# A change to a kernel

A Trainium2 kernel in raw Bass. Each change is traced through the code before it is run; then its result is given, and at the end why.

## The inputs

From the reference program:

~~~python
kernel_name = 'mk_cond_seq_d4_seqx_r8_6bc75e'
~~~

The reference program's inputs, by name, type and shape:

~~~text
x: float32 [16, 128, 128]
cond_1024: float32 [16, 128]
mask_BxSxSx11_ik0: int32 [16, 128, 128, 11]
mask_Bx1xSxS_ff0: float32 [16, 1, 128, 128]
L0_cond_ln_g: float32 [128]
L0_cond_ln_b: float32 [128]
L0_cond_Wg: float32 [128, 128]
L0_cond_bg: float32 [128]
L0_cond_Wb: float32 [128, 128]
L0_cond_bb: float32 [128]
L0_cond_Wqkv: float32 [384, 128]
L0_cond_bqkv: float32 [384]
L0_cond_Wp: float32 [128, 128]
L0_cond_bp: float32 [128]
L0_cond_W1: float32 [512, 128]
L0_cond_b1: float32 [512]
L0_cond_W2: float32 [128, 512]
L0_cond_b2: float32 [128]
L1_cond_W_self: float32 [128, 256]
L1_cond_b_self: float32 [128]
L1_cond_w_bias: float32 [11]
L1_cond_b_bias: float32 []
L1_cond_Wq: float32 [2, 128, 128]
L1_cond_bq: float32 [2, 128]
L1_cond_Wk: float32 [2, 128, 128]
L1_cond_bk: float32 [2, 128]
L1_cond_Wout: float32 [2, 16, 8, 128]
L1_cond_bout: float32 [2, 128]
L2_cond_ln_w: float32 [128]
L2_cond_ln_b: float32 [128]
L2_cond_cond_w: float32 [128, 256]
L2_cond_cond_b: float32 [256]
L2_cond_proj_in_w: float32 [128, 4096]
L2_cond_attn_proj_w: float32 [1024, 128]
L2_cond_attn_proj_b: float32 [128]
L2_cond_ff_proj_w: float32 [512, 128]
L2_cond_ff_proj_b: float32 [128]
L3_cond_w_proj: float32 [256, 128]
L3_cond_b_proj: float32 [256]
L3_cond_rms_weight: float32 [128]
~~~

## The kernel

This version passes the check below. Parts that the changes do not touch are left out, as marked.

~~~python
from contextlib import ExitStack
import concourse.bass as bass
from concourse import mybir
F32 = mybir.dt.float32
F32R = mybir.dt.float32r
BF16 = mybir.dt.bfloat16
I32 = mybir.dt.int32
ALU = mybir.AluOpType
ACT = mybir.ActivationFunctionType
AX = mybir.AxisListType.X
NB, S, D = 16, 128, 128
# ... lines 12 to 17 stand in the diff
NC0 = H0 // G
NG, NL = 20, 11
HC = 6
NC1 = 3
H1P = HC * NC1
GM = 4
# ... lines 24 to 27 left out
EPS = 1e-5
NEG = -9000000000000000.0
BIG_ROUND = 12582912.0
# ... lines 31 to 41 left out
BC_COLS, BC_N = columns(("bv0", D), ("bp0", D), ("b_self", D), ("bout", 2 * D), ("attn_b", D), ("ff_b", D),
                        ("w_bias", NL), ("b_bias", 1))
COL_COLS, COL_N = columns(("bq1", 2), ("bk1", 2), ("part_q", 1), ("part_k", 1))
CST_COLS, CST_N = columns(("ident", P), ("bd_k", H0 * NG), ("bd_v", NC1 * HC * HD0), ("cos", ROT), ("sin", ROT), ("sel4", NC0), ("sel8", H2 // 2))
def need(engine, sem, value):
    if isinstance(value, int) and value <= 0:
        return
    engine.wait_ge(sem, value)
def slots(engine, slot, first, last, total):
    for t in range(first):
        slot(t, t % 2)
    with engine.Fori(first // 2, last // 2) as i:
        for u in range(2):
            slot(2 * i + u, u)
    for t in range(last, total):
        slot(t, t % 2)
def one(b):
    return slice(b, b + 1) if isinstance(b, int) else bass.ds(b, 1)
def live(b):
    return not isinstance(b, int) or 0 <= b < NB
def build(nc, x, cond_t, cond_r, w0, bias_qk0, w1, wc, rows, bc, cols, cst_d, adj, w2, attn_w, ff_w, mask, mask_t, out,
          upto=3, dump=None):
    ctx = ExitStack()
    with ctx:
        def sb(name, shape, dt=F32, where=ctx):
            return where.enter_context(nc.sbuf_tensor(name, shape, dt))
        def sem(name):
            return ctx.enter_context(nc.semaphore(name))
        bank = [ctx.enter_context(nc.psum_tensor(f"bank{i}", [P, 512], F32)) for i in range(8)]
        X = sb("X", [P, NB, D])
        bc_sb = sb("bc_sb", [P, BC_N])
        cols_sb = sb("cols_sb", [P, COL_N])
        cst_sb = sb("cst_sb", [P, CST_N])
        carrier = sb("carrier", [P, 1])
        identB = sb("identB", [P, P], BF16)
        sel0 = sb("sel0", [P, NC0, P], BF16)
        eps_c = sb("eps_c", [P, 1])
        neg_half = sb("neg_half", [P, NB])
        AB0T = sb("AB0T", [P, 2, NB])
        AB2T = sb("AB2T", [P, 2, NB])
# ... lines 82 to 90 left out
        def cst(name):
            a, b = CST_COLS[name]
            return cst_sb[:, a:b]
        ident = cst("ident")
# ... lines 95 to 102 left out
        sel12 = sb("sel12", [3 * NC0, NC0, S], BF16, l0)
        mean0 = sb("mean0", [P, NB, 2], F32, l0)
        rstd0 = sb("rstd0", [P, NB], F32, l0)
# ... lines 106 to 140 left out
        cabs = sb("cabs", [NB, D], F32, raw)
        wabs = sb("wabs", [P, 2 * D], F32, raw)
        onesP = sb("onesP", [P, P], F32, raw)
        sb2 = sb("sb2", [NB, 2 * D], F32, raw)
        R2 = sb("R2", [NB, 2 * D], F32, raw)
        R3 = sb("R3", [NB, 2 * D], F32, raw)
        emb3 = sb("emb3", [NB, 2 * D], F32, raw)
        cq = sb("cq", [NB, D], F32, raw)
        cq_s = sb("cq_s", [NB, 3], F32, raw)
        wq = sb("wq", [P, 2 * D], F32, raw)
        wq_s = sb("wq_s", [P, 3], F32, raw)
        cqT = sb("cqT", [P, NB], F32, raw)
        condT = sb("condT", [P, NB], F32, raw)
        condR = sb("condR", [NB, D], F32, raw)
# ... lines 155 to 158 left out
        st_all = sb("st_all", [P, NB, 6], F32, raw)
        raw.close()
        Bc = sb("Bc", [P, NB, 2, NG], F32, l1)
        xs = sb("xs", [P, D], F32, l1)
# ... lines 163 to 173 left out
        VW = sb("VW", [HC * NG, 2, 2, H1P, HD0 + 1], F32, l1)
        aff = sb("aff", [P, 2, H0 * NG], F32, l1)
        mx1 = sb("mx1", [P, 2, H0], F32, l1)
        ex1 = sb("ex1", [P, 2, H1P * NG], F32, l1)
        exT = sb("exT", [HC * NG, 2, NC1 * S], F32, l1)
# ... lines 179 to 225 left out
        scr3 = nc.dram_tensor("scr3", (NB, 2 * D), F32, kind="Internal").ap()
# ... lines 227 to 230 left out
        def row(name):
            a, b = ROW_COLS[name]
            return rows_sb[:, a:b]
        def w0c(name):
            a, b = W0_COLS[name]
            return w0_sb[:, a:b]
        def wcc(name):
# ... lines 238 to 244 stand in the diff
        s_gb0, s_R0, s_R0T, s_AB0T = sem("s_gb0"), sem("s_R0"), sem("s_R0T"), sem("s_AB0T")
        s_st, s_mean0, s_ve, s_rstd0 = sem("s_st"), sem("s_mean0"), sem("s_ve"), sem("s_rstd0")
        s_bq = sem("s_bq")
        d_out = sem("d_out")
        s_qp, s_qpr, d_scr1, d_qp = sem("s_qp"), sem("s_qpr"), sem("d_scr1"), sem("d_qp")
        d_adj = sem("d_adj")
        d_w2, d_wo, d_mask, d_scr3, d_ab3 = sem("d_w2"), sem("d_wo"), sem("d_mask"), sem("d_scr3"), sem("d_ab3")
        s_act = sem("s_act")
        s_q = sem("s_q")
        s_p = sem("s_p")
        s_cqT, s_R2, s_R2T, s_R3 = sem("s_cqT"), sem("s_R2"), sem("s_R2T"), sem("s_R3")
# ... lines 256 to 273 left out
        a_at = sem("a_at")
# ... lines 275 to 278 left out
        a_h1 = sem("a_h1")
# ... lines 280 to 292 left out
        b_xs = sem("b_xs")
        b_rs = sem("b_rs")
        b_nz = sem("b_nz")
        b_cp = sem("b_cp")
        b_xT = sem("b_xT")
        b_xTs = sem("b_xTs")
        b_sf = sem("b_sf")
        b_self = sem("b_self")
        b_sT = sem("b_sT")
        b_sTs = sem("b_sTs")
# ... lines 303 to 312 left out
        b_ex = sem("b_ex")
        b_eT = sem("b_eT")
        b_eTs = sem("b_eTs")
        b_PV = sem("b_PV")
# ... lines 317 to 367 left out
        def _(sp):
            sp.dma_start(condT[:, :], cond_t).then_inc(d_cond, 16)
# ... lines 370 to 383 stand in the diff
            sp.wait_ge(s_R0, 3)
            sp.dma_start(scr0, R0[:, :]).then_inc(d_scr0, 16)
            sp.wait_ge(d_scr0, 16)
            sp.dma_start(AB0[:, :, :], scr0.rearrange("(o b) d -> o b d", o=1).to_broadcast([P, NB, 2 * D]))\
                .then_inc(d_ab0, 16)
            sp.dma_start(w1_sb[:, :], w1).then_inc(d_w1, 16)
# ... lines 390 to 398 left out
            sp.dma_start(QP1[:, :, :], scr1.rearrange("(o b) d -> o b d", o=1).to_broadcast([P, NB, D]))\
                .then_inc(d_qp, 16)
            if upto == 0:
# ... lines 402 to 415 stand in the diff
                    .then_inc(d_ab3, 16)
                sp.dma_start(maskN[:, :, :], mask.rearrange("b q k -> q b k")).then_inc(d_mask, 16)
                sp.dma_start(maskT[:, :, :], mask_t.rearrange("b k q -> k b q")).then_inc(d_mask, 16)
                sp.wait_ge(c_out, 1)
                if upto == 2:
                    sp.wait_ge(c_out, NB)
                    sp.dma_start(out.rearrange("b t d -> t b d"), X[:, :, :]).then_inc(d_out, 16)
                    sp.wait_ge(d_out, 16)
                else:
                    with sp.Fori(0, NB) as b:
                        sp.wait_ge(c_out, b + 1)
                        sp.dma_start(out[bass.ds(b, 1), :, :].rearrange("b t d -> t b d"), X[:, bass.ds(b, 1), :])\
                            .then_inc(d_out, 16)
                    sp.wait_ge(d_out, 16 * NB)
            if upto == 1:
                sp.wait_ge(b_x2, NB)
                sp.dma_start(out.rearrange("b t d -> t b d"), X[:, :, :]).then_inc(d_out, 16)
                sp.wait_ge(d_out, 16)
        @block.tensor
        def _(pe):
            def busy(n, into):
                for _ in range(n):
                    pe.matmul(into[:, :], identB[:, :], sel0[:, :, :].rearrange("p c s -> p (c s)"), start=True,
                              stop=True)
            pe.wait_ge(d_cond, 64)
            pe.matmul(bank[7][0:NB, 0:2 * D], condT[:, :], wcc("gb"), start=True, stop=True).then_inc(s_gb0, 1)
            pe.matmul(bank[5][0:NB, 0:D], condT[:, :], wcc("self_q"), start=True, stop=True).then_inc(s_qp, 1)
# ... lines 443 to 449 stand in the diff
            pe.wait_ge(s_one, 1)
            pe.wait_ge(s_q, 1)
            pe.matmul(bank[3][:, 0:1], onesP[:, :], wq_s[:, 0:1], start=True, stop=True).then_inc(s_p, 1)
            pe.wait_ge(s_const, 7)
            pe.wait_ge(s_idr, 1)
            pe.wait_ge(d_w0, 32)
            pe.wait_ge(d_bqk, 48)
            pe.wait_ge(s_AB0T, 1)
            def l0_slot(t, u):
                g, f, e = t, t - 1, t - 2
                front, att, end = live(g), live(f), live(e)
# ... lines 461 to 463 left out
                def scores(r):
# ... lines 465 to 470 left out
                    for c in range(NC0):
                        w = wide(c)
                        last = pe.matmul(bank[3 + r % 3][:, c * S:w * S], pack[rows_r, v, 0, c, :],
# ... lines 474 to 476 left out
                def scores_t(r):
# ... lines 478 to 482 left out
                    for c in range(NC0):
# ... lines 484 to 486 left out
                        last = pe.matmul(dst[:, c * S:(c + 1) * S], sel0[32 * r:32 * r + 8, c, :], mT0[32 * r:32 * r + 8, :],
                                         start=False, stop=True)
                    last.then_inc(a_ST, 1)
                def values(r):
# ... lines 491 to 494 left out
                    for c in range(NC0):
                        n = G * r + c
                        w = min(n + 4, H0)
                        last = pe.matmul(bank[6][:, n * VW0:w * VW0], P0[:, r % 2, c * S:(c + 1) * S],
# ... lines 499 to 504 left out
                def project(n, c):
                    last = pe.matmul(bank[1 + n][:, c * S:(c + 1) * S], w0c("qk"[n])[:, c * P:(c + 1) * P],
# ... lines 507 to 527 left out
                if end:
                    if isinstance(e, int) and e == 0:
                        pe.wait_ge(d_w1, 16)
# ... lines 531 to 537 left out
                        project(0, c)
                if front:
                    need(pe, a_pack, 2 * g)
                    busy(BUSY, bank[2])
                if att:
                    need(pe, a_nm, 2 * f + 2)
                    need(pe, a_V, min(g + 1, NB) if isinstance(g, int) else g + 1)
                    pe.matmul(bank[7][:, 128:256], nm0[:, :], identB[:, :], start=True, stop=True)\
# ... lines 546 to 549 left out
                if att:
# ... lines 551 to 553 left out
                if att:
# ... lines 555 to 557 left out
                if att:
                    values(0)
                if front:
                    project(1, 3)
# ... lines 562 to 584 stand in the diff
            pe.wait_ge(g_bc, 4)
            for n in range(NB // GM):
                last = pe.transpose(bank[1][:, n * GM * NG:(n + 1) * GM * NG],
                                    vb1[:, GM * n:GM * (n + 1), :].rearrange("p a c -> p (a c)"),
                                    ident[0:GM * NG, 0:GM * NG])
# ... lines 590 to 595 stand in the diff
                def weighted(d):
                    need(pe, b_eTs, 2 * e + 1 + d)
                    if d == 0:
                        need(pe, b_VW, e + 1)
# ... lines 600 to 614 stand in the diff
                        need(pe, b_kbd, 2 * a + 1 + d)
# ... lines 616 to 621 stand in the diff
                    for d in range(2):
                        pe.matmul(bank[1][:, 256 + NG * d:256 + NG * (d + 1)], w1c("k")[:, d * D:(d + 1) * D],
                                  selfT[:, v, 0:NG], start=True, stop=True)
                    for d in range(2):
                        last = pe.matmul(bank[1][:, d * S:(d + 1) * S], w1c("q")[:, d * D:(d + 1) * D],
# ... lines 627 to 648 stand in the diff
                              w1c("out"), start=True, stop=True).then_inc(b_kv, 1)
            slots(pe, l1_slot, 4, NB, NB + 3)
# ... lines 651 to 655 left out
            def l2_slot(t, u):
                g, f, a = t, t - 1, t - 2
                lead, front, att = live(g), live(f), live(a)
                v = 1 - u
                def project(j):
# ... lines 661 to 672 left out
                    if j < 6:
# ... lines 674 to 677 left out
                        last = pe.matmul(dst[:, :], uTl[:, v, :], w2h[:, cs], start=False, stop=True)
                    else:
                        c0 = FF if j == 6 else 0
                        for c in range(FF // P):
                            last = pe.matmul(dst[:, c * S:(c + 1) * S], w_ff[:, c0 + c * P:c0 + (c + 1) * P],
                                             uT2[:, v, :], start=True, stop=True)
                    last.then_inc(c_pj, 1)
                def turn(j):
# ... lines 686 to 690 left out
                    for c in range(4):
                        last = pe.transpose(bank[3][:, c * S:(c + 1) * S], qkt[:, j % 2, c * P:(c + 1) * P], ident)
                    last.then_inc(c_T, 1)
                def rough(r):
# ... lines 695 to 699 left out
                    for c in range(4):
                        last = pe.matmul(bank[7][:, c * S:(c + 1) * S], qkB[h0:h0 + 64, 0, c0 + c, :],
                                         qkB[h0:h0 + 64, 1, c0 + c, :], start=True, stop=True)
                    last.then_inc(c_G, 1)
                def scores_t(r):
# ... lines 705 to 710 left out
                    for c in range(4):
# ... lines 712 to 714 left out
                        last = pe.matmul(dst, sel2[h0:h0 + 24, c0 + c, :], mT2[h0:h0 + 24, :],
# ... lines 716 to 792 left out
                if att:
# ... lines 794 to 797 left out
                    for c in range(FF // P):
                        last = pe.matmul(bank[0][:, 384:512], ffT[:, u, c, :], w_fo[:, c, :], start=False,
# ... lines 800 to 807 left out
            slots(pe, l2_slot, 4, NB, NB + 2)
        @block.vector
        def _(dve):
            dve.wait_ge(s_gb0, 1)
            dve.wait_ge(d_cond, 64)
            dve.tensor_tensor(gb0[:, :], bank[7][0:NB, 0:2 * D], row("gb0"), ALU.add).then_inc(s_R0, 1)
            dve.wait_ge(s_R0, 1)
            dve.tensor_tensor(R0[:, D:2 * D], gb0[:, 0:D], row("ln_b0"), ALU.mult).then_inc(s_R0, 1)
            dve.tensor_tensor(R0[:, 0:D], gb0[:, 0:D], row("ln_g0"), ALU.mult)
            dve.wait_ge(s_R0, 2)
# ... lines 818 to 830 stand in the diff
                dve.tensor_copy(bqk_part[:, n, :], rest).then_inc(s_bq, 1)
                if n < 2:
                    dve.wait_ge(s_bq, 2 * n + 1)
# ... lines 834 to 839 stand in the diff
                instruction.then_inc(s_q, 1)
# ... lines 841 to 852 stand in the diff
                def maxima(r):
# ... lines 854 to 856 left out
                    dve.tensor_reduce(m0[:, r, :], bank[3 + r % 3][:, :].rearrange("p (c k) -> p c k", c=NC0),
                                      AX, ALU.max).then_inc(a_max, 1)
                def packed(n):
                    need(dve, a_rnd, 2 * g + 1 + n)
                    need(dve, a_ST, NC0 * (g - 1))
                    dve.tensor_tensor(pack[:, u, n, :, :].rearrange("p c s -> p (c s)"), bank[1 + n][:, :],
                                      rnd[:, n, :], ALU.subtract).then_inc(a_pack, 1)
# ... lines 864 to 901 left out
                if live(e):
                    need(dve, a_h1, e + 1)
                    dve.bn_stats(st0[:, :], h1[:, u, :]).then_inc(a_bn, 1)
                if live(e):
# ... lines 906 to 908 left out
                    dve.bn_aggr(mv0[:, u, :], st0[:, :]).then_inc(a_bn, 1)
                if live(e):
                    for n, (flt, lab, cnt, vb) in enumerate(((labF0, lab0, cnt0, vb0), (labF1, lab1, cnt1, vb1))):
                        need(dve, g_flt, 2 * e + 1 + n)
                        dve.tensor_reduce(cnt[:, e, :], flt[:, :].rearrange("p (m l) -> p m l", l=NL),
                                          AX, ALU.add).then_inc(g_cnt, 1)
                        need(dve, g_lab, 2 * e + 1 + n)
# ... lines 916 to 924 stand in the diff
                    dve.reciprocal(rc0[:, :], O[:, :, HD0]).then_inc(a_rc, 1)
                    need(dve, a_rc, f + 1)
                    need(dve, a_atT, f)
                    dve.scalar_tensor_tensor(out=at0[:, :].rearrange("p (h d) -> p h d", h=H0), in0=O[:, :, 0:HD0],
# ... lines 929 to 974 stand in the diff
            dve.wait_ge(g_cnt, 2 * NB)
            dve.wait_ge(g_vb, 2 * NB)
            for cnt, vb in ((cnt0, vb0), (cnt1, vb1)):
                dve.tensor_scalar(cnt[:, :, :], cnt[:, :, :], 0.0, NEG, ALU.is_le, ALU.mult).then_inc(g_bc, 1)
# ... lines 979 to 988 left out
            dve.wait_ge(g_bc, 6)
# ... lines 990 to 995 stand in the diff
                def affinity(d):
                    need(dve, b_S, 2 * a + 1 + d)
                    need(dve, b_ex, 2 * a - 1 + d)
                    dve.scalar_tensor_tensor(
                        out=aff[:, d, :].rearrange("p (h m) -> p h m", m=NG),
                        in0=bank[3 + d][:, 0:H0 * NG].rearrange("p (h m) -> p h m", m=NG), scalar=1.0 / HD0 ** 0.5,
                        in1=Bc[:, a, d, :].unsqueeze(1).to_broadcast([P, H0, NG]), op0=ALU.mult, op1=ALU.add)\
                        .then_inc(b_aff, 1)
                def maximum(d):
                    need(dve, b_aff, 2 * a + 1 + d)
# ... lines 1006 to 1014 stand in the diff
                    need(dve, b_xs, g + 1)
                    dve.tensor_reduce(rsum[:, :], xs[:, :], AX, ALU.add).then_inc(b_rs, 1)
                if live(a):
                    maximum(0)
                if live(g):
                    need(dve, b_rs, g + 1)
# ... lines 1021 to 1023 left out
                if live(g):
                    need(dve, b_nz, g + 1)
                    need(dve, b_self, g)
                    dve.scalar_tensor_tensor(out=cpart[:, :], in0=QP1[:, g, :], scalar=nz[:, :], in1=bcv("b_self"),
                                             op0=ALU.mult, op1=ALU.add).then_inc(b_cp, 1)
                if live(a):
                    maximum(1)
                if live(g):
                    need(dve, b_sf, g + 1)
                    need(dve, b_cp, g + 1)
                    need(dve, b_sB, g)
# ... lines 1035 to 1040 stand in the diff
                if live(e):
                    need(dve, b_rc, e + 1)
                    dve.tensor_tensor(on1[:, :, :].rearrange("p e (h d) -> p e h d", h=H0), O[:, :, :, 0:HD0],
                                      rc1[:, :, :].unsqueeze(3).to_broadcast([P, 2, H0, HD0]), ALU.mult)\
# ... lines 1045 to 1050 left out
                if live(f):
                    need(dve, b_kv, f + 1)
                    need(dve, b_PV, 2 * (f - 1))
                    dve.tensor_tensor(VW[:, v, :, :, 0:HD0],
                                      bank[2][0:HC * NG, 0:288].rearrange("p (e h d) -> p e h d", e=2, d=HD0),
                                      cst("bd_v")[0:HC * NG, :].rearrange("p (h d) -> p h d", d=HD0).unsqueeze(1)
                                      .to_broadcast([HC * NG, 2, H1P, HD0]), ALU.mult).then_inc(b_VW, 1)
                if live(e):
# ... lines 1059 to 1065 stand in the diff
            dve.wait_ge(e_l, NB)
            dve.memset(nm2[:, :], 0.0).then_inc(c_const, 1)
            dve.tensor_tensor(bsum2[:, :], bcv("attn_b"), bcv("ff_b"), ALU.add).then_inc(c_const, 1)
            inv_s = 1.41421 / 2.0 ** 0.5
            def l2_slot(t, u):
                g, f, a, e = t, t - 1, t - 2, t - 3
                lead, front, att, tail = live(g), live(f), live(a), live(e)
                v = 1 - u
                def masked(r):
                    need(dve, c_ST, 4 * a + r + 1)
                    need(dve, c_PV, 4 * a + r - 1)
                    dve.tensor_tensor(P2[:, r % 2, :].rearrange("p (h q) -> p h q", h=G),
                                      bank[4 + r % 2][:, :].rearrange("p (h q) -> p h q", h=G),
                                      maskT[:, one(a), :].to_broadcast([P, G, S]), ALU.add).then_inc(c_SM, 1)
# ... lines 1080 to 1089 left out
                def rotate(j):
# ... lines 1091 to 1096 left out
                    for n in range(2):
                        x0, x1 = (1 - n) * ROT // 2, n * ROT // 2
                        last = dve.tensor_tensor(rsin[:, :, x1:x1 + ROT // 2], src[:, :, x0:x0 + ROT // 2],
# ... lines 1100 to 1198 left out
                if front:
# ... lines 1200 to 1216 left out
                    dve.tensor_tensor(mr2[:, 1, :, :], mr2[:, 0, :, :], parts[:, :, 8:16], ALU.subtract)\
# ... lines 1218 to 1220 left out
                if tail:
                    need(dve, c_y, e + 1)
                    dve.tensor_tensor(X[:, e, :], y3[:, :], AB3[:, e, D:2 * D], ALU.add).then_inc(c_out, 1)
            slots(dve, l2_slot, 4, NB, NB + 3)
        @block.scalar
        def _(act):
            act.wait_ge(d_cond, 64)
# ... lines 1228 to 1239 stand in the diff
                    need(act, a_ST, NC0 * f + r + 1)
                    need(act, a_PV, NC0 * f + r - 1)
                    act.activation(P0[:, r % 2, :], bank[3 + (r + 1) % 3][:, :], ACT.Exp).then_inc(a_P, 1)
                def rounded(n):
# ... lines 1244 to 1246 left out
                    act.activation(rnd[:, n, :], bank[1 + n][:, :], ACT.Copy, scale=cols_sb[:, c0:c0 + 1])\
# ... lines 1248 to 1278 left out
            slots(act, l0_slot, 4, NB - 2, NB + 2)
            if upto < 1:
                return
            def l1_slot(t, u):
                g, f, a, e = t, t - 1, t - 2, t - 3
                v = 1 - u
                def exps(d):
                    need(act, b_sub, 2 * a + 1 + d)
                    need(act, b_eT, 2 * a - 1 + d)
                    act.activation(ex1[:, d, 0:H0 * NG], aff[:, d, :], ACT.Exp).then_inc(b_ex, 1)
                if live(g):
# ... lines 1290 to 1295 stand in the diff
                    need(act, b_kbd, 2 * f)
                    for d in range(2):
                        c0 = COL_COLS["bk1"][0] + d
                        act.activation(kT1[:, d, :], bank[1][:, 256 + NG * d:256 + NG * (d + 1)], ACT.Identity,
                                       bias=cols_sb[:, c0:c0 + 1]).then_inc(b_kT, 1)
                    for d in range(2):
# ... lines 1302 to 1312 stand in the diff
                if live(g):
                    cs = bass.ds(g * W2P, W2P)
                    act.activation(w2h[:, cs], w2raw[:, cs], ACT.Copy).then_inc(e_h, 1)
                    need(act, b_sT, g + 1)
                    need(act, b_q, g - 1)
                    act.activation(selfT[:, u, :], bank[0][:, 256:384], ACT.Copy).then_inc(b_sTs, 1)
                    act.activation(selfR[:, u, :, :],
                                   bank[0][:, 256:256 + NG].unsqueeze(1).to_broadcast([P, HC, NG]), ACT.Copy)\
                        .then_inc(b_sTs, 1)
            act.wait_ge(d_w2, 16)
            slots(act, l1_slot, 4, NB, NB + 3)
# ... lines 1324 to 1327 left out
            def l2_slot(t, u):
                g, f, a, e = t, t - 1, t - 2, t - 3
                lead, front, att, tail = live(g), live(f), live(a), live(e)
# ... lines 1331 to 1397 left out
                if att:
                    results(1)
                    need(act, c_tab, a)
                    act.activation(tab[:, :], eps_c[:, :], ACT.Exp).then_inc(c_tab, 1)
                if front:
                    need(act, c_mT, f + 1)
                    need(act, c_ST, 4 * f)
                    act.activation(mT2[:, :], bank[7][:, 0:128], ACT.Copy).then_inc(c_mTs, 1)
            slots(act, l2_slot, 4, NB, NB + 3)
        @block.gpsimd
        def _(pool):
            pool.memset(onesP[:, :], 1.0).then_inc(s_one, 1)
            pool.memset(eps_c[:, :], EPS).then_inc(s_const, 1)
            pool.memset(neg_half[:, :], -0.5).then_inc(s_const, 1)
            pool.memset(nm0[:, :], 0.0).then_inc(s_const, 1)
            for n in range(2):
# ... lines 1414 to 1429 stand in the diff
                if live(e):
                    need(pool, a_h1, e)
                    pool.tensor_tensor(xb0[:, :], X[:, e, :], bcv("bp0"), ALU.add).then_inc(a_xb, 1)
                if live(e):
                    for n, (flt, lab, parts, m) in enumerate(((labF0, lab0, P, NG), (labF1, lab1, GM * NG, GN))):
                        need(pool, g_flt, 2 * e + 1 + n)
                        need(pool, g_vb, 2 * e - 1 + n)
                        pool.tensor_tensor(lab[:, :].rearrange("p (m l) -> p m l", l=NL),
                                           flt[:, :].rearrange("p (m l) -> p m l", l=NL),
                                           w_lab[0:parts, :].unsqueeze(1).to_broadcast([parts, m, NL]),
                                           ALU.mult).then_inc(g_lab, 1)
                if live(e):
                    need(pool, a_bn, 2 * e + 2)
                    pool.tensor_tensor(ve0[:, :], mv0[:, u, 1:2], eps_c[:, :], ALU.add).then_inc(a_ve, 1)
# ... lines 1444 to 1458 left out
            def l1_slot(t, u):
# ... lines 1460 to 1491 left out
            def l2_slot(t, u):
                g, f, a, e = t, t - 1, t - 2, t - 3
                lead, front, att, tail = live(g), live(f), live(a), live(e)
# ... lines 1495 to 1530 left out
    (wq, bq), (wk, bk), (wv, bv) = (per_head(t) for t in range(3))
# ... lines 1532 to 1546 left out
    bc = np.concatenate([placed(bv).reshape(-1)] + [g[k].reshape(-1) for k in (
        "L0_cond_bp", "L1_cond_b_self", "L1_cond_bout", "L2_cond_attn_proj_b", "L2_cond_ff_proj_b",
        "L1_cond_w_bias", "L1_cond_b_bias")])[None]
    part = np.arange(P) % 32 // HD0
    part_q, part_k = np.array([0, 1, 0, 1], np.float32)[part], np.array([0, 0, 1, 1], np.float32)[part]
    cols = np.stack([*g["L1_cond_bq"], *g["L1_cond_bk"], part_q, part_k], axis=1)
# ... lines 1553 to 1557 left out
    cst = np.concatenate([np.eye(P, dtype=np.float32), bd_k, np.tile(bd_v, (1, NC1)), cos, cos, -sin, sin,
                          (np.arange(P)[:, None] % NC0 == np.arange(NC0)[None]).astype(np.float32),
                          (np.arange(P)[:, None] % 8 == np.arange(8)[None]).astype(np.float32)], axis=1)
# ... lines 1561 to 1582 left out
~~~

## The check

Each version is built for the chip and then run in the instruction-level simulator with its race detector on. The run must end, and the outputs must be finite and agree with the reference within bounds. A version can fail by a data race, a semaphore race, a deadlock, NaN or inf, wrong values, a read of memory that it has not written, or a refusal by the build. The simulator fills memory that was never written with NaN and refuses most reads of bytes that still belong to an earlier tile.

## Change 1, to the kernel above

~~~diff
--- before.py
+++ after.py
@@ -12,6 +12,7 @@
 P = 128
 H0, HD0 = 16, 8
 WARM = 12
+FILL = 4
 BUSY = 4
 VW0 = 32
 G = 4
@@ -238,7 +239,7 @@
             a, b = WC_COLS[name]
             return wc_sb[:, a:b]
         d_x = [sem(f"d_x{n}") for n in range(4)]
-        d_cond, d_w0, d_bc, d_w1 = sem("d_cond"), sem("d_w0"), sem("d_bc"), sem("d_w1")
+        d_cond, d_cst, d_w0, d_bc, d_w1 = sem("d_cond"), sem("d_cst"), sem("d_w0"), sem("d_bc"), sem("d_w1")
         d_scr0, d_ab0, d_bqk = sem("d_scr0"), sem("d_ab0"), sem("d_bqk")
         s_const = sem("s_const")
         s_idr = sem("s_idr")
@@ -370,14 +371,15 @@
             sp.dma_start(condR[:, :], cond_r).then_inc(d_cond, 16)
             sp.dma_start(wc_sb[:, :], wc).then_inc(d_cond, 16)
             sp.dma_start(rows_sb[:, :], rows.to_broadcast([NB, ROW_N])).then_inc(d_cond, 16)
-            sp.dma_start(cst_sb[:, :], cst_d).then_inc(d_bc, 16)
+            sp.dma_start(cst_sb[:, :], cst_d).then_inc(d_cst, 16)
             sp.dma_start(w0_sb[:, :], w0).then_inc(d_w0, 16)
             sp.dma_start(bqk_raw[:, :], bias_qk0).then_inc(d_w0, 16)
             x_tok = x.rearrange("b t d -> t b d")
             for n in range(4):
                 sp.dma_start(X[:, 4 * n:4 * n + 4, :], x_tok[:, 4 * n:4 * n + 4, :]).then_inc(d_x[n], 16)
-            sp.dma_start(bc_sb[:, :], bc.to_broadcast([P, BC_N])).then_inc(d_bc, 16)
-            sp.dma_start(cols_sb[:, :], cols).then_inc(d_bc, 16)
+                if n == 0:
+                    sp.dma_start(bc_sb[:, :], bc.to_broadcast([P, BC_N])).then_inc(d_bc, 16)
+                    sp.dma_start(cols_sb[:, :], cols).then_inc(d_bc, 16)
             sp.wait_ge(s_bq, 5)
             for n in range(3):
                 sp.dma_start(bqk[NC0 * n:NC0 * (n + 1), :], bqk_part[:, n, :]).then_inc(d_bqk, 16)
@@ -402,14 +404,14 @@
                 sp.wait_ge(a_x1, NB)
                 sp.dma_start(out.rearrange("b t d -> t b d"), X[:, :, :]).then_inc(d_out, 16)
                 sp.wait_ge(d_out, 16)
-            sp.wait_ge(s_R3, 2)
-            sp.dma_start(scr3, R3[:, :]).then_inc(d_scr3, 16)
-            sp.wait_ge(d_scr3, 16)
             n2 = 3 * H2 * HD2
             sp.dma_start(w2raw[:, :], w2[:, 0:n2]).then_inc(d_w2, 16)
             sp.dma_start(w_ff[:, :], w2[:, n2:n2 + 2 * FF]).then_inc(d_wo, 16)
             sp.dma_start(w_at[:, :, :], attn_w.rearrange("(c p) n -> p c n", p=P)).then_inc(d_wo, 16)
             sp.dma_start(w_fo[:, :, :], ff_w.rearrange("(c p) n -> p c n", p=P)).then_inc(d_wo, 16)
+            sp.wait_ge(s_R3, 2)
+            sp.dma_start(scr3, R3[:, :]).then_inc(d_scr3, 16)
+            sp.wait_ge(d_scr3, 16)
             if upto >= 2:
                 sp.wait_ge(b_x2, NB)
                 sp.dma_start(AB3[:, :, :], scr3.rearrange("(o b) d -> o b d", o=1).to_broadcast([P, NB, 2 * D]))\
@@ -443,7 +445,7 @@
             pe.wait_ge(s_act, 1)
             pe.matmul(bank[4][0:NB, 0:2 * D], siluT[:, :], wcc("sb"), start=True, stop=True).then_inc(s_p, 1)
             pe.wait_ge(s_R0, 3)
-            pe.wait_ge(d_bc, 48)
+            pe.wait_ge(d_cst, 16)
             for n in range(2):
                 last = pe.transpose(bank[6][:, n * NB:(n + 1) * NB], R0[:, n * D:(n + 1) * D], ident[0:NB, 0:NB])
             last.then_inc(s_R0T, 1)
@@ -562,23 +564,29 @@
                 if att:
                     scores_t(2)
                     values(1)
+                    if isinstance(g, int) and g == 2:
+                        pe.wait_ge(a_h1, 1)
+                        pe.wait_ge(s_q, 16)
+                        pe.wait_ge(s_R2, 3)
+                        pe.transpose(bank[0][:, 0:NB], cq[:, :], ident[0:NB, 0:NB]).then_inc(s_p, 1)
+                        for n in range(2):
+                            last = pe.transpose(bank[0][:, (n + 1) * NB:(n + 2) * NB], R2[:, n * D:(n + 1) * D],
+                                                ident[0:NB, 0:NB])
+                        last.then_inc(s_R2T, 1)
+                    if isinstance(g, int) and g == 3:
+                        pe.wait_ge(a_h1, 2)
+                        pe.matmul(bank[0][0:NB, 0:2 * D], cqT[:, :], wq[:, :], start=True, stop=True).then_inc(s_p, 1)
                     scores_t(3)
                     values(2)
                     values(3)
                 if isinstance(g, int) and g == 0:
-                    second_setup()
-            def second_setup():
-                pe.wait_ge(s_q, 16)
-                pe.transpose(bank[5][:, 0:NB], cq[:, :], ident[0:NB, 0:NB]).then_inc(s_p, 1)
-                pe.wait_ge(s_R2, 3)
-                for n in range(2):
-                    last = pe.transpose(bank[4][:, n * NB:(n + 1) * NB], R2[:, n * D:(n + 1) * D], ident[0:NB, 0:NB])
-                last.then_inc(s_R2T, 1)
-                pe.wait_ge(s_cqT, 1)
-                pe.matmul(bank[3][0:NB, 0:2 * D], cqT[:, :], wq[:, :], start=True, stop=True).then_inc(s_p, 1)
-                busy(WARM, bank[6])
-                pe.wait_ge(s_cqT, 2)
-                pe.wait_ge(s_R3, 2)
+                    pe.wait_ge(s_q, 2)
+                    pe.wait_ge(s_R2, 1)
+                    busy(WARM, bank[6])
+                if isinstance(g, int) and g == 2:
+                    pe.wait_ge(s_cqT, 2)
+                if isinstance(g, int) and g == 3:
+                    pe.wait_ge(s_R3, 1)
             slots(pe, l0_slot, 4, NB - 2, NB + 2)
             if upto < 1:
                 return
@@ -590,6 +598,7 @@
             last.then_inc(g_bcT, 1)
             pe.wait_ge(g_bc, 5)
             pe.wait_ge(a_h1, NB)
+            pe.wait_ge(a_at, NB)
             def l1_slot(t, u):
                 g, f, a, e = t, t - 1, t - 2, t - 3
                 v = 1 - u
@@ -600,15 +609,12 @@
                         need(pe, b_on, e)
                     w = HC * (HD0 + 1)
                     for c in range(NC1):
-                        last = pe.matmul(bank[7][:, (NC1 * d + c) * w:(NC1 * d + c + 1) * w],
+                        n = min(c + 2, NC1)
+                        last = pe.matmul(bank[7][:, (NC1 * d + c) * w:(NC1 * d + n) * w],
                                          exT[:, d, c * S:(c + 1) * S],
-                                         VW[:, v, d, c * HC:(c + 1) * HC, :].rearrange("p h d -> p (h d)"),
+                                         VW[:, v, d, c * HC:n * HC, :].rearrange("p h d -> p (h d)"),
                                          start=True, stop=True)
                     last.then_inc(b_PV, 1)
-                if live(g):
-                    need(pe, b_xs, g + 1)
-                    need(pe, b_sTs, 2 * g)
-                    pe.transpose(bank[0][:, 0:S], xs[:, :], ident).then_inc(b_xT, 1)
                 if live(a):
                     for d in range(2):
                         need(pe, b_qs, 2 * a + 2)
@@ -616,6 +622,18 @@
                         need(pe, b_aff, 2 * a - 1 + d)
                         pe.matmul(bank[3 + d][:, 0:H0 * NG], qT1[:, u, d, :], kbd[:, u, d, :], start=True,
                                   stop=True).then_inc(b_S, 1)
+                if live(g):
+                    need(pe, b_xs, g + 1)
+                    need(pe, b_sTs, 2 * g)
+                    pe.transpose(bank[0][:, 0:S], xs[:, :], ident).then_inc(b_xT, 1)
+                if live(e):
+                    for d in range(2):
+                        need(pe, b_ex, 2 * e + 1 + d)
+                        need(pe, b_eTs, 2 * e - 1 + d)
+                        for c in range(NC1):
+                            last = pe.transpose(bank[5 + d][0:HC * NG, c * S:(c + 1) * S],
+                                                ex1[:, d, c * HC * NG:(c + 1) * HC * NG], ident)
+                        last.then_inc(b_eT, 1)
                 if live(f):
                     need(pe, b_sTs, 2 * f + 2)
                     need(pe, b_qs, 2 * f)
@@ -627,22 +645,16 @@
                                          selfT[:, v, :], start=True, stop=True)
                     last.then_inc(b_q, 1)
                 if live(g):
+                    if not live(e):
+                        busy(FILL, bank[6])
                     need(pe, b_xTs, g + 1)
                     pe.matmul(bank[0][:, 128:256], xT1[:, :], w1c("self"), start=True, stop=True).then_inc(b_sf, 1)
                 if live(e):
-                    for d in range(2):
-                        need(pe, b_ex, 2 * e + 1 + d)
-                        need(pe, b_eTs, 2 * e - 1 + d)
-                        for c in range(NC1):
-                            last = pe.transpose(bank[5 + d][0:HC * NG, c * S:(c + 1) * S],
-                                                ex1[:, d, c * HC * NG:(c + 1) * HC * NG], ident)
-                        last.then_inc(b_eT, 1)
+                    weighted(0)
+                    weighted(1)
                 if live(g):
                     need(pe, b_self, g + 1)
                     pe.transpose(bank[0][:, 256:384], selfTok[:, :], ident).then_inc(b_sT, 1)
-                if live(e):
-                    weighted(0)
-                    weighted(1)
                 if live(f):
                     need(pe, b_VW, f)
                     pe.matmul(bank[2][0:HC * NG, 0:288], selfR[:, v, :, :].rearrange("p r m -> p (r m)"),
@@ -818,13 +830,6 @@
             dve.tensor_tensor(R0[:, D:2 * D], R0[:, D:2 * D], gb0[:, D:2 * D], ALU.add).then_inc(s_R0, 1)
             dve.wait_ge(s_qp, 1)
             dve.tensor_copy(qp_r[:, :], bank[5][0:NB, 0:D]).then_inc(s_qpr, 1)
-            for b in range(NB):
-                if b % 4 == 0:
-                    dve.wait_ge(d_x[b // 4], 16)
-                dve.bn_stats(st_all[:, b, :], X[:, b, :]).then_inc(s_st, 1)
-            for b in range(NB):
-                dve.wait_ge(s_st, b + 1)
-                dve.bn_aggr(mean0[:, b, :], st_all[:, b, :]).then_inc(s_mean0, 1)
             dve.wait_ge(d_w0, 32)
             rest = bqk_raw[:, :]
             for n in range(3):
@@ -834,6 +839,10 @@
                     dve.tensor_tensor(bqk_rest[:, n, :], rest, bqk_part[:, n, :], ALU.subtract).then_inc(s_bq, 1)
                     dve.wait_ge(s_bq, 2 * n + 2)
                     rest = bqk_rest[:, n, :]
+            dve.wait_ge(d_x[0], 16)
+            dve.bn_stats(st_all[:, 0, :], X[:, 0, :]).then_inc(s_st, 1)
+            dve.wait_ge(s_st, 1)
+            dve.bn_aggr(mean0[:, 0, :], st_all[:, 0, :]).then_inc(s_mean0, 1)
             steps = iter(range(1, 100))
             def step(instruction):
                 k = next(steps)
@@ -841,12 +850,50 @@
                 dve.wait_ge(s_q, k)
             dve.wait_ge(s_act, 3)
             step(dve.tensor_reduce(wq_s[:, 0:1], wabs[:, :], AX, ALU.add))
-            dve.wait_ge(s_mean0, NB)
-            dve.wait_ge(s_rstd0, 1)
+            dve.wait_ge(s_p, 1)
+            dve.tensor_tensor(sb2[:, :], bank[4][0:NB, 0:2 * D], row("cond_b"), ALU.add).then_inc(s_R2, 1)
             def input_of(n):
                 need(dve, a_xnT, n)
                 dve.tensor_scalar(xn[:, :], X[:, n, :], mean0[:, n, 0:1], rstd0[:, one(n)],
                                   ALU.subtract, ALU.mult).then_inc(a_xn, 1)
+            dve.wait_ge(s_rstd0, 1)
+            input_of(0)
+            for b in range(1, NB):
+                if b % 4 == 0:
+                    dve.wait_ge(d_x[b // 4], 16)
+                dve.bn_stats(st_all[:, b, :], X[:, b, :]).then_inc(s_st, 1)
+            for b in range(1, NB):
+                dve.wait_ge(s_st, b + 1)
+                dve.bn_aggr(mean0[:, b, :], st_all[:, b, :]).then_inc(s_mean0, 1)
+            dve.wait_ge(s_p, 2)
+            step(dve.tensor_scalar(wq_s[:, 1:2], bank[3][:, 0:1], 1.0 / (2 * D * D), EPS, ALU.mult, ALU.max))
+            dve.wait_ge(s_const, 7)
+            dve.wait_ge(d_bc, 32)
+            def second_setup():
+                dve.wait_ge(s_R2, 1)
+                dve.scalar_tensor_tensor(out=R2[:, D:2 * D], in0=sb2[:, 0:D], scalar=1.0, in1=row("ln_b2"),
+                                         op0=ALU.add, op1=ALU.mult).then_inc(s_R2, 1)
+                dve.scalar_tensor_tensor(out=R2[:, 0:D], in0=sb2[:, 0:D], scalar=1.0, in1=row("ln_w2"),
+                                         op0=ALU.add, op1=ALU.mult)
+                dve.wait_ge(s_R2, 2)
+                dve.tensor_tensor(R2[:, D:2 * D], R2[:, D:2 * D], sb2[:, D:2 * D], ALU.add).then_inc(s_R2, 1)
+                step(dve.tensor_reduce(cq_s[:, 0:1], cabs[:, :], AX, ALU.max))
+                step(dve.tensor_scalar(cq_s[:, 0:1], cq_s[:, 0:1], EPS, None, ALU.max))
+                step(dve.tensor_scalar(cq_s[:, 2:3], cq_s[:, 0:1], 1.0 / 127.0, None, ALU.mult))
+                step(dve.reciprocal(cq_s[:, 1:2], cq_s[:, 2:3]))
+                step(dve.tensor_scalar(cq[:, :], condR[:, :], cq_s[:, 1:2], None, ALU.mult))
+                step(dve.tensor_scalar(cq[:, :], cq[:, :], BIG_ROUND, None, ALU.add))
+                step(dve.tensor_scalar(cq[:, :], cq[:, :], BIG_ROUND, 127.0, ALU.subtract, ALU.min))
+                step(dve.tensor_scalar(cq[:, :], cq[:, :], -128.0, cq_s[:, 2:3], ALU.max, ALU.mult))
+                step(dve.tensor_tensor(cq[:, :], cq[:, :], condR[:, :], ALU.subtract))
+                step(dve.reciprocal(wq_s[:, 2:3], wq_s[:, 1:2]))
+                step(dve.tensor_scalar(wq[:, :], wcc("proj"), wq_s[:, 2:3], None, ALU.mult))
+                step(dve.tensor_scalar(wq[:, :], wq[:, :], BIG_ROUND, None, ALU.add))
+                step(dve.tensor_scalar(wq[:, :], wq[:, :], BIG_ROUND, 1.0, ALU.subtract, ALU.min))
+                step(dve.tensor_tensor(cq[:, :], cq[:, :], condR[:, :], ALU.add))
+                step(dve.tensor_scalar(wq[:, :], wq[:, :], -1.0, wq_s[:, 1:2], ALU.max, ALU.mult))
+                step(dve.tensor_tensor(wq[:, :], wq[:, :], wcc("proj"), ALU.subtract))
+                step(dve.tensor_tensor(wq[:, :], wq[:, :], wcc("proj"), ALU.add))
             def l0_slot(t, u):
                 g, f, e, z = t, t - 1, t - 2, t - 3
                 v = 1 - u
@@ -916,9 +963,26 @@
                         dve.tensor_reduce(vb[:, e, :], lab[:, :].rearrange("p (m l) -> p m l", l=NL),
                                           AX, ALU.add).then_inc(g_vb, 1)
                 if live(g + 1):
+                    if isinstance(g, int) and g == 0:
+                        dve.wait_ge(s_rstd0, 2)
                     input_of(g + 1)
                 if live(g):
                     packed(1)
+                if isinstance(t, int) and t == 1:
+                    second_setup()
+                if isinstance(t, int) and t == 2:
+                    dve.wait_ge(s_p, 3)
+                    dve.wait_ge(s_R2T, 1)
+                    dve.tensor_copy(cqT[:, :], bank[0][:, 0:NB]).then_inc(s_cqT, 1)
+                    dve.tensor_copy(AB2T[:, :, :], bank[0][:, NB:3 * NB].rearrange("p (n b) -> p n b", n=2))\
+                        .then_inc(s_cqT, 1)
+                if isinstance(t, int) and t == 3:
+                    dve.wait_ge(s_p, 4)
+                    dve.tensor_tensor(emb3[:, :], bank[0][0:NB, 0:2 * D], row("b_proj"), ALU.add).then_inc(s_R3, 1)
+                    dve.wait_ge(s_R3, 1)
+                    dve.tensor_copy(R3[:, D:2 * D], emb3[:, D:2 * D])
+                    dve.scalar_tensor_tensor(out=R3[:, 0:D], in0=emb3[:, 0:D], scalar=1.0, in1=row("rms_w"),
+                                             op0=ALU.add, op1=ALU.mult).then_inc(s_R3, 1)
                 if live(f):
                     need(dve, a_PV, NC0 * f + NC0)
                     O = bank[6][:, 0:H0 * VW0].rearrange("p (h d) -> p h d", h=H0)
@@ -929,46 +993,6 @@
                                              scalar=1.0 / D ** 0.5,
                                              in1=rc0[:, :].unsqueeze(2).to_broadcast([P, H0, HD0]),
                                              op0=ALU.mult, op1=ALU.mult).then_inc(a_at, 1)
-            input_of(0)
-            dve.wait_ge(s_p, 1)
-            dve.tensor_tensor(sb2[:, :], bank[4][0:NB, 0:2 * D], row("cond_b"), ALU.add).then_inc(s_R2, 1)
-            dve.wait_ge(s_R2, 1)
-            dve.scalar_tensor_tensor(out=R2[:, D:2 * D], in0=sb2[:, 0:D], scalar=1.0, in1=row("ln_b2"),
-                                     op0=ALU.add, op1=ALU.mult).then_inc(s_R2, 1)
-            dve.scalar_tensor_tensor(out=R2[:, 0:D], in0=sb2[:, 0:D], scalar=1.0, in1=row("ln_w2"),
-                                     op0=ALU.add, op1=ALU.mult)
-            dve.wait_ge(s_R2, 2)
-            dve.tensor_tensor(R2[:, D:2 * D], R2[:, D:2 * D], sb2[:, D:2 * D], ALU.add).then_inc(s_R2, 1)
-            step(dve.tensor_reduce(cq_s[:, 0:1], cabs[:, :], AX, ALU.max))
-            step(dve.tensor_scalar(cq_s[:, 0:1], cq_s[:, 0:1], EPS, None, ALU.max))
-            step(dve.tensor_scalar(cq_s[:, 2:3], cq_s[:, 0:1], 1.0 / 127.0, None, ALU.mult))
-            step(dve.reciprocal(cq_s[:, 1:2], cq_s[:, 2:3]))
-            step(dve.tensor_scalar(cq[:, :], condR[:, :], cq_s[:, 1:2], None, ALU.mult))
-            step(dve.tensor_scalar(cq[:, :], cq[:, :], BIG_ROUND, None, ALU.add))
-            step(dve.tensor_scalar(cq[:, :], cq[:, :], BIG_ROUND, 127.0, ALU.subtract, ALU.min))
-            step(dve.tensor_scalar(cq[:, :], cq[:, :], -128.0, cq_s[:, 2:3], ALU.max, ALU.mult))
-            step(dve.tensor_tensor(cq[:, :], cq[:, :], condR[:, :], ALU.subtract))
-            dve.wait_ge(s_p, 2)
-            step(dve.tensor_scalar(wq_s[:, 1:2], bank[3][:, 0:1], 1.0 / (2 * D * D), EPS, ALU.mult, ALU.max))
-            step(dve.reciprocal(wq_s[:, 2:3], wq_s[:, 1:2]))
-            step(dve.tensor_scalar(wq[:, :], wcc("proj"), wq_s[:, 2:3], None, ALU.mult))
-            step(dve.tensor_scalar(wq[:, :], wq[:, :], BIG_ROUND, None, ALU.add))
-            step(dve.tensor_scalar(wq[:, :], wq[:, :], BIG_ROUND, 1.0, ALU.subtract, ALU.min))
-            step(dve.tensor_tensor(cq[:, :], cq[:, :], condR[:, :], ALU.add))
-            step(dve.tensor_scalar(wq[:, :], wq[:, :], -1.0, wq_s[:, 1:2], ALU.max, ALU.mult))
-            step(dve.tensor_tensor(wq[:, :], wq[:, :], wcc("proj"), ALU.subtract))
-            step(dve.tensor_tensor(wq[:, :], wq[:, :], wcc("proj"), ALU.add))
-            dve.wait_ge(s_p, 3)
-            dve.tensor_copy(cqT[:, :], bank[5][:, 0:NB]).then_inc(s_cqT, 1)
-            dve.wait_ge(s_R2T, 1)
-            dve.tensor_copy(AB2T[:, :, :], bank[4][:, 0:2 * NB].rearrange("p (n b) -> p n b", n=2)).then_inc(s_cqT, 1)
-            dve.wait_ge(s_p, 4)
-            dve.tensor_tensor(emb3[:, :], bank[3][0:NB, 0:2 * D], row("b_proj"), ALU.add).then_inc(s_R3, 1)
-            dve.wait_ge(s_R3, 1)
-            dve.tensor_copy(R3[:, D:2 * D], emb3[:, D:2 * D])
-            dve.scalar_tensor_tensor(out=R3[:, 0:D], in0=emb3[:, 0:D], scalar=1.0, in1=row("rms_w"), op0=ALU.add,
-                                     op1=ALU.mult).then_inc(s_R3, 1)
-            dve.wait_ge(s_const, 7)
             slots(dve, l0_slot, 4, NB - 2, NB + 3)
             if upto < 1:
                 return
@@ -990,6 +1014,10 @@
             dve.wait_ge(a_x1, NB)
             dve.wait_ge(d_qp, 16)
             dve.wait_ge(g_pad, 3)
+            def staged(n):
+                need(dve, b_xT, n)
+                need(dve, b_rs, n)
+                dve.tensor_copy(xs[:, :], X[:, n, :]).then_inc(b_xs, 1)
             def l1_slot(t, u):
                 g, f, a, e = t, t - 1, t - 2, t - 3
                 v = 1 - u
@@ -1006,9 +1034,6 @@
                     dve.tensor_reduce(mx1[:, d, :], aff[:, d, :].rearrange("p (h m) -> p h m", m=NG), AX,
                                       ALU.max).then_inc(b_mx, 1)
                 O = bank[7][:, 0:2 * H1P * (HD0 + 1)].rearrange("p (e h d) -> p e h d", e=2, d=HD0 + 1)[:, :, 0:H0, :]
-                if live(g):
-                    need(dve, b_xT, g)
-                    dve.tensor_copy(xs[:, :], X[:, g, :]).then_inc(b_xs, 1)
                 if live(a):
                     affinity(0)
                 if live(g):
@@ -1035,6 +1060,8 @@
                     need(dve, b_sT, g)
                     dve.tensor_tensor(selfTok[:, :], cpart[:, :], bank[0][:, 128:256], ALU.add)\
                         .then_inc(b_self, 1)
+                if live(g + 1):
+                    staged(g + 1)
                 if live(e):
                     need(dve, b_PV, 2 * e + 2)
                     dve.reciprocal(rc1[:, :, :], O[:, :, :, HD0]).then_inc(b_rc, 1)
@@ -1059,7 +1086,8 @@
                     need(dve, b_sum, 2 * e + 2)
                     dve.scalar_tensor_tensor(out=X[:, e, :], in0=sum1[:, 1, :], scalar=0.0, in1=X[:, e, :],
                                              op0=ALU.max, op1=ALU.add).then_inc(b_x2, 1)
-            slots(dve, l1_slot, 4, NB, NB + 3)
+            staged(0)
+            slots(dve, l1_slot, 4, NB - 2, NB + 3)
             if upto < 2:
                 return
             dve.wait_ge(b_x2, NB)
@@ -1228,12 +1256,13 @@
             act.activation(siluT[:, :], condT[:, :], ACT.Silu).then_inc(s_act, 1)
             act.activation(cabs[:, :], condR[:, :], ACT.Abs).then_inc(s_act, 1)
             act.activation(wabs[:, :], wcc("proj"), ACT.Abs).then_inc(s_act, 1)
-            act.wait_ge(d_bc, 48)
+            act.wait_ge(d_cst, 16)
             act.activation(identB[:, :], ident, ACT.Copy).then_inc(s_idr, 1)
             act.wait_ge(s_R0T, 1)
             act.activation(AB0T[:, :, :], bank[6][:, 0:2 * NB].rearrange("p (n b) -> p n b", n=2), ACT.Copy)\
                 .then_inc(s_AB0T, 1)
             act.wait_ge(s_AB0T, 1)
+            act.wait_ge(d_bc, 32)
             def l0_slot(t, u):
                 g, f, e = t, t - 1, t - 2
                 def exps(r):
@@ -1290,6 +1319,11 @@
                     need(act, b_xT, g + 1)
                     need(act, b_sf, g)
                     act.activation(xT1[:, :], bank[0][:, 0:S], ACT.Copy).then_inc(b_xTs, 1)
+                if live(e):
+                    for d in range(2):
+                        need(act, b_eT, 2 * e + 1 + d)
+                        need(act, b_PV, 2 * e - 1 + d)
+                        act.activation(exT[:, d, :], bank[5 + d][0:HC * NG, 0:NC1 * S], ACT.Copy).then_inc(b_eTs, 1)
                 if live(f):
                     need(act, b_q, f + 1)
                     need(act, b_S, 2 * (f - 1))
@@ -1302,11 +1336,6 @@
                         c0 = COL_COLS["bq1"][0] + d
                         act.activation(qT1[:, v, d, :], bank[1][:, d * S:(d + 1) * S], ACT.Identity,
                                        bias=cols_sb[:, c0:c0 + 1]).then_inc(b_qs, 1)
-                if live(e):
-                    for d in range(2):
-                        need(act, b_eT, 2 * e + 1 + d)
-                        need(act, b_PV, 2 * e - 1 + d)
-                        act.activation(exT[:, d, :], bank[5 + d][0:HC * NG, 0:NC1 * S], ACT.Copy).then_inc(b_eTs, 1)
                 if live(a):
                     exps(0)
                     exps(1)
@@ -1414,16 +1443,21 @@
                 pool.memset(V0[:, n, :, HD0], 1.0)
                 pool.memset(V0[:, n, :, HD0 + 1:VW0], 0.0).then_inc(s_const, 1)
             pool.wait_ge(s_const, 5)
-            pool.wait_ge(s_mean0, NB)
-            pool.tensor_tensor(rstd0[:, :], mean0[:, :, 1], eps_c[:, :].to_broadcast([P, NB]), ALU.add)\
-                .then_inc(s_ve, 1)
-            pool.wait_ge(s_ve, 1)
-            pool.tensor_tensor(rstd0[:, :], rstd0[:, :], neg_half[:, :], ALU.pow).then_inc(s_rstd0, 1)
-            pool.wait_ge(d_bc, 48)
+            def deviations(first, end):
+                pool.wait_ge(s_mean0, end)
+                pool.tensor_tensor(rstd0[:, first:end], mean0[:, first:end, 1],
+                                   eps_c[:, :].to_broadcast([P, end - first]), ALU.add).then_inc(s_ve, 1)
+                pool.wait_ge(s_ve, 1 if first == 0 else 2)
+                pool.tensor_tensor(rstd0[:, first:end], rstd0[:, first:end], neg_half[:, first:end], ALU.pow)\
+                    .then_inc(s_rstd0, 1)
+            deviations(0, 1)
+            pool.wait_ge(d_cst, 16)
             pool.tensor_copy(sel12[:, :, :], cst("sel4")[0:3 * NC0, :].unsqueeze(2).to_broadcast([3 * NC0, NC0, S]))\
                 .then_inc(s_const, 1)
             pool.tensor_copy(sel0[:, :, :], cst("sel4").unsqueeze(2).to_broadcast([P, NC0, P]))\
                 .then_inc(s_const, 1)
+            deviations(1, NB)
+            pool.wait_ge(d_bc, 32)
             w_lab = bcv("w_bias")
             def l0_slot(t, u):
                 f, e = t - 1, t - 2
~~~

### Trace

1. Hunks in order.
 - FILL = 4 is added.
 - A semaphore `d_cst` now carries the `cst_sb` load. `d_bc` keeps `bc_sb` and `cols_sb`, 32 in total.
 - Those two loads move behind the first X piece.
 - The `w2raw`, `w_ff`, `w_at` and `w_fo` loads move ahead of the `s_R3` wait and the `scr3` store.
 - PE: the second setup leaves slot 0, moves to bank 0 and is spread over slots 2 and 3.
 - PE layer 1: `a_at` wait, wider `weighted` matmuls, reordered slot, FILL matmuls into bank 6.
 - DVE: statistics of block 0 come first, `second_setup` sits in slot 1, the `cqT` copies in slot 2, `R3` in slot 3, and `xs` is staged one slot ahead.
 - ACT: `exT` copies move earlier, and the `d_cst`/`d_bc` waits are split.
 - Pool: `rstd0` is made in two parts.

2. DMA counts. `d_cst` receives one increment of 16; PE, ACT and Pool wait for 16. `d_bc` receives two, and ACT, DVE and Pool wait for 32. Any subset of two DMAs gives at most 31 before both land, so 32 means both. The printed 48 waits on PE, ACT and Pool are all replaced. DVE reads of `cst` follow `s_const` 7, which Pool posts after `d_cst`.

3. Statistics. DVE does `bn_stats` 0, waits `s_st` 1, then aggregates (`s_mean0` 1). Pool's `deviations(0, 1)` waits 1, adds (`s_ve` 1), then pow gives `s_rstd0` 1. DVE waits that and runs `input_of(0)`. Then blocks 1 to 15 bring `s_mean0` to 16; `deviations(1, NB)` writes columns 1:16, waits `s_ve` 2 and posts `s_rstd0` 2. Can `input_of(1)` read early? In slot 0 `dve.wait_ge(s_rstd0, 2)` precedes it. Column 0 is not rewritten. Pool's `neg_half` and `eps_c` are under `s_const` 5.

4. Is there a startup cycle? DVE needs `s_act` 3 (ACT after `d_cond`), `s_p` 1 (PE after `s_act` 1), `s_rstd0` 1 (Pool after memsets), and `s_p` 2 (PE after `s_q` 1, `s_one`). PE's `s_R0T` needs only `s_act` 1, `s_R0` 3 and `d_cst`. PE then waits `s_const` 7, which comes after `deviations(0, 1)`. `bqk_part` needs `d_w0`, behind DVE's earlier waits on `s_gb0`, `d_cond`, `s_R0` and `s_qp`. Nothing closes a loop.

5. Step numbers. Step 1 is the `wabs` sum and 2 is `wq_s[:, 1:2]`. Steps 3 to 11 are the nine `cq_s`/`cq` instructions ending in the first `condR` subtract. Then 12 is the reciprocal, 13 to 15 are `wq`, 16 is the final `cq` add, and 17 to 19 finish `wq`. PE waits `s_q` 16 before transposing `cq`, which is exact. Does PE read `wq` too early? Its matmul is in slot 3; slot 2 ended with `pe.wait_ge(s_cqT, 2)`, and DVE posts that after waiting `s_q` 19. `cqT` is ordered by the same wait.

6. Banks 3, 4 and 6 after slot 0. Slot 1 scores reuse banks 3 to 5. PE waits `s_q` 2 (bank 3 column read) and `s_R2` 1 (`sb2` read from bank 4; the bank 5 copy `qp_r` is earlier on the strict FIFO DVE queue). WARM writes bank 6, whose `R0T` reader ended at `s_AB0T`.

7. Bank 0 in slots 2 and 3. PE waits `a_h1` 1, then writes columns 0:48; DVE copies and posts `s_cqT` 2, and PE waits for that at slot end. Slot 3 waits `a_h1` 2, writes 0:256 on 16 partitions, and is closed by `s_R3` 1. The earlier `need(pe, a_V, ...)` also precedes both. Other layer 0 users of bank 0, and the engine that posts `a_h1`, are in left-out lines. Does the wait starve? PE has issued `scores_t(2)`, `values(1)` and `project(1, 3)` by then, and its `s_q` 16 and `s_R2` 3 come from DVE slot 1, which needs nothing of PE slot 2. DVE's slot 2 block needs only already posted PE work and `packed(1)`. No printed cycle.

8. `weighted`: w = 54. For d = 0, c = 0 writes 0:108, c = 1 writes 54:162, c = 2 writes 108:162. The foreign half of each is overwritten by the next start=True matmul, and matmuls complete in program order. d = 1 covers 162:324. `VW` slices end at 18 = H1P. Final contents equal the old ones.

9. FILL writes bank 6 only when e is not live, slots 0 to 2; slot 3 starts the transposes into it from the same engine. Is the layer 0 reader done? The added `pe.wait_ge(a_at, NB)` covers the read of O. `identB` and `sel0` are in the outer stack.

10. Staging. `staged(0)`, then slot g issues `staged(g + 1)` after waiting `b_xT` g+1 (PE transposed xs g) and `b_rs` g+1 (DVE summed it). The DVE loop covers slots 4 to 13, so symbolic g+1 reaches 14; static slot 14 stages 15 and slot 15 stages none. PE's transposition of g waits `b_xs` g+1, posted one slot before.

11. Layer 1 order. PE slot: scores(a), xs transpose, ex transposes(e), q/k(f), self, weighted(e), selfTok transpose. ACT: `xT1`, `exT`(e), then kT/qT(f), exps(a). `exT` needs `b_eT`, posted before q/k. Weighted needs `b_eTs` 2e+2 and `b_VW` e+1, the latter from the previous DVE slot. DVE's `selfTok` needs `b_sf`, issued before weighted. DVE `VW`(f) writes the half that weighted(e) reads, under `b_PV` 2(f-1) = 2e+2. It drains.

12. Moved SP loads. Formerly they followed `s_R3` 2 and `d_scr3` 16. Two things go with that: nothing now orders these loads after the `raw` buffers' last use, and ACT's `d_w2` wait no longer implies that the `scr3` store has read `R3`. `raw.close()` precedes the `l1` buffers from `Bc` on, so these can take the bytes of `R3`. Could an early load hit `raw` bytes, or a layer 1 write meet the `R3` read? The places of `w2raw`, `w_ff`, `w_at`, `w_fo`, the full offsets of `raw` and `l1`, and the waits before layer 1 on Pool are left out. `s_R3` 2 itself posts in slot 3, long before layer 1, but that does not order a DMA read. This stays open, with no printed overlap.

13. `AB3` still follows `d_scr3` 16, so `scr3` is written before it is read back. `w_ff` and the rest have their own `d_wo`.

14. Weighing: counts, banks and slot orders close on printed lines. The riskiest new access is the bank 0 setup, closed by `a_h1` with `s_cqT` 2 and `s_R3` 1; the riskiest lost order is step 12, which could only give a data race through an unseen overlay. The forecast is a pass, with that reservation.

Verdict before the run: it passes the check (chance of passing: 66 in 100).

### Result

The version failed with a data race.

~~~text
RaceCondition: Single-core race (core 0)
WRITE(selfTok) without proper synchronization with prior op READ(R3) that updates d_scr3 to 16, but this WRITE only waited on d_scr3 >= 0. The prior op is SDMA packets on HWDGE queue of SP (qSPDynamicHW) engines 0,1,2,3,4,5,6,7,8,9,10,11,12,13,14,15 (#45 on engine 0).
Prior Instruction I-103 :  SP DMACopy wait:S[s_R3]>=2 out=[dt.float32@scr3_set:[[256, 16], [1, 256]]] in=[dt.float32@R3_set:[[256, 16], [1, 256]]] queue=qSPDynamicHW mode=Copy oob_is_err=True cce_op=AluOpType.bypass single_packet=False ant_dge_precooked=True  update:S[d_scr3]+=16
Current Instruction I-3295 : DVE TensorTensor wait:S[b_cp]>=1 out=[dt.float32@selfTok_set:[[128, 128], [1, 128]]] in=[dt.float32@cpart_set:[[128, 128], [1, 128]], dt.float32@bank0_set+128:[[512, 128], [1, 128]]] op=AluOpType.add  update:S[b_self]++1
~~~

## Trying a fix

Step 12 left this open: the unseen overlay is `selfTok` (I-3295, DVE) on bytes of `R3`, still read by I-103, whose end is `d_scr3` 16. A repair needs that wait on DVE before layer 1; there it precedes `b_xs`, hence the ACT writes too, keeping the early loads.

~~~diff
--- before.py
+++ after.py
@@ -1015,4 +1015,5 @@
             dve.wait_ge(d_qp, 16)
             dve.wait_ge(g_pad, 3)
+            dve.wait_ge(d_scr3, 16)
             def staged(n):
                 need(dve, b_xT, n)
~~~

`d_scr3` gets one increment of 16, so the wait is exact and orders every later DVE write after the `R3` read; ACT's first printed layer 1 write follows through `b_xs` and `b_xT`. No cycle is likely: the store needs only `s_R3` 2, posted in slot 3. Pool's left-out layer 1 writes and the moved loads' addresses might hide a second fault. A pass is the likelier end. Chance of passing: 82 in 100.

The patched version passed the check.

The run confirms that the wait removes the reported race, with the four loads still early; the patched version was not run on a chip. The patch cures the fault. In return, DVE may not stage layer 1 before the store ends. The forecast's doubt about Pool rested on left-out lines; the check found no race there. "needs that wait on DVE" is too narrow: a `d_scr3` wait beside ACT's `d_w2` wait would restore the old order.

## Why change 1 failed

By the Trainium skill's page "DMA: Bandwidth & Descriptors", the full completion count shows that a transfer's data has landed, so the store's read of `R3` is then over too. Before the change, SP issued the `w2raw` load only after `d_scr3` reached 16, so `act.wait_ge(d_w2, 16)` also proved the store done. ACT passed that on by `b_xTs`, PE by `b_sf`, and DVE waited for `b_sf` before writing `selfTok`. After the change the load is issued ahead of the store, so its count shows nothing about the store.

On a chip. The hazard is real, since a late store could send overwritten bytes to `scr3`. Slot 3 posts `s_R3`, long before layer 1, so corruption may be rare (not run).

The trace in hindsight. Step 12 found the lost order and left it undecided: "This stays open, with no printed overlap." Step 14 then forecast a pass all the same. The assumption was that without exact offsets the reuse need not count.

The printed code shows `R3 = sb("R3", ..., raw)`, then `raw.close()`, then `sb("Bc", ..., l1)` and its successors, so reuse of freed bytes is the purpose of that order. The remaining question was what else orders layer 1 writes after the store. DVE's last printed waits before layer 1 in the failing version, `a_x1`, `d_qp`, `g_pad`, include no `d_scr3`. The only printed `d_scr3` wait there is on SP, and the printed SP work behind it (the `AB3` and mask loads and the output stores) comes after `sp.wait_ge(b_x2, NB)`, so it cannot order the first write of `selfTok`.

Step 12 also asked whether the early weight loads could hit `raw` bytes. The patched version leaves those loads early and passed, so the check found no such race. The counts in steps 2, 5, 8 and 10 hold on recounting. Step 11 is off by one slot: `b_VW` e+1 comes from DVE slot e+1, two slots before `weighted(e)` and not one, which does no harm. Step 14's "close on printed lines" says too much: step 7 had left the poster of `a_h1` and other users of bank 0 to left-out lines.

To carry over. When a DMA is moved ahead of a semaphore wait on its queue, list every engine that waits on that DMA's own semaphore and ask which earlier transfer the wait also proved finished. If that transfer reads bytes that are written again later, as those of a buffer freed by a closed stack are, the later write must still be ordered after that read, here by a wait of its own or through another engine.
